# A change to a kernel

A Trainium2 kernel in raw Bass. Each change is traced through the code before it is run; then its result is given, and at the end why.

## The inputs

The reference program's inputs, by name, type and shape:

~~~text
x: float32 [1250, 1024]
src: int32 [40000]
dst: int32 [40000]
L0_gnn_W: float32 [1024, 1024]
L0_gnn_b: float32 [1024]
L0_ffn_Wm: float32 [1024, 1024]
L0_ffn_bm: float32 [1024]
L0_ffn_expert_emb: float32 [128, 16]
L0_ffn_W1: float32 [16, 128, 64]
L0_ffn_b1: float32 [16, 64]
L0_ffn_W2: float32 [16, 64, 128]
L0_ffn_b2: float32 [16, 128]
L0_ffn_Wo: float32 [1024, 1024]
L0_ffn_bo: float32 [1024]
L1_gnn_W: float32 [1024, 1024]
L1_gnn_a: float32 [1, 2048]
L1_ffn_router_w: float32 [1024, 8]
L1_ffn_w1: float32 [1024, 512]
L1_ffn_b1: float32 [512]
L1_ffn_w2: float32 [512, 1024]
L1_ffn_b2: float32 [1024]
L2_gnn_W: float32 [1024, 1024]
L2_gnn_b: float32 [1024]
L2_ffn_W_in: float32 [1024, 512]
L2_ffn_b_in: float32 [512]
L2_ffn_W_out: float32 [512, 1024]
L2_ffn_b_out: float32 [1024]
L3_gnn_rms_w: float32 [1024]
L3_gnn_W_down: float32 [1024, 256]
L3_gnn_Wl: float32 [256, 256]
L3_gnn_Wr: float32 [256, 256]
L3_gnn_att: float32 [4, 64]
L3_gnn_W_up: float32 [256, 1024]
L3_ffn_sg_w: float32 [256, 1024]
L3_ffn_su_w: float32 [256, 1024]
L3_ffn_sd_w: float32 [1024, 256]
L3_ffn_router_w: float32 [8, 1024]
L3_ffn_routing_bias: float32 [8]
L3_ffn_wg: float32 [8, 256, 1024]
L3_ffn_wu: float32 [8, 256, 1024]
L3_ffn_wd: float32 [8, 1024, 256]
~~~

## The kernel

This version passes the check below. Parts that the changes do not touch are left out, as marked.

~~~python
from contextlib import ExitStack
import concourse.bass as bass
from concourse import mybir
F32 = mybir.dt.float32
F16 = mybir.dt.float16
BF16 = mybir.dt.bfloat16
U16 = mybir.dt.uint16
I32 = mybir.dt.int32
ALU = mybir.AluOpType
ACT = mybir.ActivationFunctionType
AX_X = mybir.AxisListType.X
RMAX = bass.bass_isa.ReduceOp.max
P = 128
# ... lines 14 to 18 left out
HID = 256
EDGES = 40000
T = -(-NODES // P)
NP = T * P
# ... lines 23 to 34 left out
R = 32
WINS = NP // R + 2
# ... lines 37 to 41 left out
def ds(i, n=1):
    return bass.ds(i, n)
def wait(e, sem, value):
    if isinstance(value, int) and value <= 0:
# ... lines 46 to 64 left out
def program(nc, A, out):
    xl_table = nc.dram_tensor("xl_table", (NP, HID), F32).ap()
    xr_table = nc.dram_tensor("xr_table", (WINS * R, HID), F32).ap()
# ... lines 68 to 72 left out
    with ctx:
# ... lines 74 to 245 left out
        tab_f = tab.bitcast(F32).rearrange("p (t s n) -> p t s n", s=2, n=HID)
# ... lines 247 to 278 left out
        att_col = area("weights", [2], F32)
# ... lines 280 to 284 left out
        step_no = area("adj", [R], F32)
        sides = area("adj", [R, 4], F32)
        row_in = area("adj", [R], F32)
# ... lines 288 to 297 left out
        inverse = area("adj", [NP // R], F32)
# ... lines 299 to 331 left out
        before = area("bias", [P], F16)
# ... lines 333 to 390 left out
        s_bias = sem("bias_loaded")
# ... lines 392 to 437 left out
        s_tab = sem("table_split")
        s_table = sem("tables_stored")
# ... lines 440 to 513 left out
        SPLIT = n - sum(l[4] * max(1, l[5] // HALF) for l in LOADS if isinstance(l[3], str))
        def load_weights(e, store, first, end):
# ... lines 516 to 520 left out
            for name, dram, high, low, blocks, columns, free in LOADS[begin:names.index(end) if end else None]:
# ... lines 522 to 527 left out
                skipped = n - sum(l[4] * max(1, l[5] // HALF) for l in LOADS[:names.index(name)] if isinstance(l[3], str))
                def body(h, name=name, n=n, skipped=skipped, high=high, low=low, src=src, width=width, per=per):
                    for b in range(2):
                        k, c = (h, b * width) if per == 2 else (h * 2 + b, 0)
                        m = n + h * 2 + b
                        part = (slice(None), ds(k, 1), slice(c, c + width))
# ... lines 534 to 536 left out
                        if store and isinstance(low, str) and low == "max":
                            e.tensor_reduce(high[:, h * 2 + b:h * 2 + b + 1], flat, AX_X, ALU.max,
                                            apply_absolute_value=True).then_inc(s_w, 1)
                        elif store and isinstance(low, str):
# ... lines 541 to 562 left out
        def wait_own(e, what, value):
            wait(e, what, value)
            if not isinstance(value, int):
# ... lines 566 to 571 left out
        EX0 = GU0 + K
        def load_part(e, store, at, src, row, c, high, low):
            later = at - (EX0 + 12)
            b = later % 4 if later >= 0 else at % 2
            nth = at // 2 if later < 0 else later // 4 + ((EX0 + 12) // 2 if b < 2 else 0)
            if store:
                e.wait_ge(s_stage[b], (nth + 1) * 16)
                e.tensor_copy(high, parts[b]).then_inc(s_wh, 1)
                e.wait_ge(s_wh, at + 1 - GU0 + SPLIT)
                e.tensor_tensor(low, parts[b], high, ALU.subtract).then_inc(s_w, 1)
            else:
                if later in (2, 3):
                    e.wait_ge(s_gu, U3)
                else:
                    e.wait_ge(s_w, at - (1 if later < 2 else 3))
                e.dma_start(parts[b], src[:, row, c:c + HALF]).then_inc(s_stage[b], 16)
        gu_src = A["L3_gu"].rearrange("(k p) n -> p k n", p=P)
        dn_src = A["L3_down"].rearrange("(k p) n -> p k n", p=P)
        def load_shared(e, store):
            for k in range(K):
                load_part(e, store, GU0 + k, gu_src, E3 * K + k, 0, gu_h[:, 1, k, :], gu_l[:, 1, k, :])
        def load_shared_down(e, store):
            for part in range(4):
                k, c = part // 2, part % 2 * HALF
                load_part(e, store, EX0 + 12 * E3 + part, dn_src, E3 * 2 + k, c, dn_all[0][:, k, c:c + HALF], dn_all[1][:, k, c:c + HALF])
        def load_expert(e, store, n, first=0, end=12):
            side = n % 3
            if store and first == 0 and n >= 3:
                done = e.value_load(meta[0:1, TILES + n - 3:TILES + n - 2], min_val=1, max_val=TILES)
                e.wait_ge(s_tgu, done)
                e.sem_inc(s_met, 1)
            elif store and first == 0:
                e.wait_ge(*((s_gu, U3) if n else (s_out, 11 * T)))
            for part in range(first, min(end, K)):
                load_part(e, store, EX0 + 12 * n + part, gu_src, n * K + part, 0, gu_h[:, side, part, :], gu_l[:, side, part, :])
            if store and end > K and n >= 3:
                e.wait_ge(s_y, done)
                e.sem_inc(s_met, 1)
            for part in range(max(first - K, 0), end - K):
                k, c = part // 2, part % 2 * HALF
                load_part(e, store, EX0 + 12 * n + K + part, dn_src, n * 2 + k, c, dn_h[:, side, k, c:c + HALF], dn_l[:, side, k, c:c + HALF])
        def tiles(e, body, drain):
            middle = e.value_load(meta[0:1, TILES + 8:TILES + 9], min_val=8, max_val=TILES // 2 - 3)
            for j in range(2):
                body((0, 0), j, lambda back: back <= j)
            with e.Fori(0, middle) as h:
                for j in range(2):
                    body((h, 1), j, lambda back: True)
            for j in range(2):
                body((middle, 1), j, lambda back: back >= 0)
            for j in range(drain):
                body((middle, 2), j, lambda back: back > j)
            return middle
        def tile(i, j, back=0, each=1, more=0):
            return i[0] * (2 * each) + ((i[1] * 2 + j - back) * each + more)
        def visits(e, body, drain):
            middle = e.value_load(blocks_i[0:1, 0:1], min_val=NC // U - 2, max_val=NC * WINS // U)
            for j in range(U):
                body((0, 0), j, lambda back: back <= j)
            with e.Fori(0, middle) as h:
                for j in range(U):
                    body((h, 1), j, lambda back: True)
            for j in range(U):
                body((middle, 1), j, lambda back: back >= 0 or j < U - 1)
            for j in range(drain):
                body((middle, 2), j, lambda back: back > j)
            return middle
        def visit(i, j, back=0):
            return i[0] * U + (i[1] * U + j - back)
        def count(i, j, back, each, more):
            return i[0] * (each * U) + ((i[1] * U + j - back) * each + more)
        def uses(i):
            return i[0] * 64 + (i[1] + 1) * 64
        block = ctx.enter_context(nc.Block())
        @block.sync
        def _(sp):
            sp.dma_start(edge_i[0:EP, 0, :], A["src"]).then_inc(s_edges, 16)
            sp.dma_start(edge_i[0:EP, 1, :], A["dst"]).then_inc(s_edges, 16)
            sp.dma_start(span_i[0:NC, :], A["dst_chunks"]).then_inc(s_edges, 16)
            sp.wait_ge(s_pad, 1)
# ... lines 652 to 671 stand in the diff
            sp.reg_mov(chunk, 0)
            sp.reg_mov(again, 0)
            def load_visit(i, j, live):
                c = sp.snap(chunk, min_val=0, max_val=NC + U - 1)
                k = sp.snap(again, min_val=0, max_val=WINS)
                base = sp.value_load(visits_i[0:1, ds(c * 3)], min_val=0, max_val=NP)
                times = sp.value_load(visits_i[0:1, ds(c * 3 + 1)], min_val=1, max_val=WINS)
                column = sp.value_load(visits_i[0:1, ds(c * 3 + 2)], min_val=0, max_val=NC - 1)
                start = sp.snap((base + k * R).with_bounds(min_val=0, max_val=NP), min_val=0, max_val=NP)
# ... lines 681 to 691 stand in the diff
                    if not h and not a:
                        sp.wait_ge(s_norm, 1)
                    sp.dma_start(sums[a * R:(a + 1) * R, :, h * (HID // 4):(h + 1) * (HID // 4)],
                                 state[h * R:(h + 1) * R, a:a + 4 * (T - 1) + 1:4, 0:HID // 4]).then_inc(s_sums, 16)
            load_shared(sp, False)
            load_expert(sp, False, 0)
            load_expert(sp, False, 1, 0, 2)
            sp.wait_ge(s_placed, 2 * T * 16)
            for b in range(2):
                sp.dma_start(slots_f[b], slot_table[b * P:(b + 1) * P, :]).then_inc(s_slots[b], 16)
            load_expert(sp, False, 1, 2)
            for n in range(2, E3):
                load_expert(sp, False, n)
            load_shared_down(sp, False)
            with sp.Fori(0, T - 1) as i:
                sp.wait_ge(s_add, i * 2 + (T + 2))
                sp.dma_start(out[ds(i * P, P), :], x[:, ds(i), :].rearrange("p a n -> p (a n)")).then_inc(s_store, 16)
            sp.wait_ge(s_add, 3 * T)
            sp.dma_start(out[(T - 1) * P:NODES, :], x[0:LAST, T - 1, :]).then_inc(s_store, 16)
            sp.wait_ge(s_store, 16 * T)
        @block.gpsimd
        def _(pool):
            pool.memset(x[:, T - 1, :], 0.0).then_inc(s_pad, 1)
            pool.memset(ident[:, :], 0.0)
            pool.memset(ones[:, :], 1.0)
            pool.memset(one16[:, :], 1.0)
            pool.memset(eps[:, 0:1], LN_EPS)
            pool.memset(eps[:, 1:2], LN_EPS * RMS_EPS)
            pool.memset(nothing, 0.0)
            pool.memset(xhat[:, :], 0.0)
            pool.memset(visit_f[0:NC + U, 0:1], float(NP))
            pool.memset(visit_f[0:NC + U, 1:2], 1.0)
            pool.memset(visit_f[0:NC + U, 2:3], float(NC - 1))
            def count(to, pattern, base=0, channel_multiplier=0):
                return pool.iota(to, pattern, base=base, channel_multiplier=channel_multiplier,
                                 allow_small_or_imprecise_dtypes=True)
            count(win_lo[:, :], [[P, T]])
            count(win_neg[:, :], [[-P, T]])
            count(chunk_no[:, :], [[0, 1]], channel_multiplier=1)
            count(rank[:, :], [[-1, 16]], base=16)
            count(part_i[:, 0:1], [[0, 1]], channel_multiplier=1)
            count(numbers, [[1, 11]], channel_multiplier=11)
            count(src_row, [[1, NP]])
            count(dst_row, [[1, P]]).then_inc(s_pool, 1)
            pool.wait_ge(s_pool, 1)
            pool.affine_select(out=ident[:, :], in_=ident[:, :], compare_op=ALU.not_equal, fill=1.0, base=0,
                               pattern=[[-1, P]], channel_multiplier=1).then_inc(s_pool, 1)
            pool.wait_ge(s_pool, 2)
            pool.tensor_copy(identb[:, :], ident[:, :])
            pool.tensor_copy(ident16[:, :], ident[:, :]).then_inc(s_const, 1)
            pool.wait_ge(s_hits, 1)
            pool.partition_all_reduce(hit_all[0:NC, :], hit[0:NC, :], NC, RMAX).then_inc(s_hits, 1)
            load_weights(pool, True, "L0_gnn_W", "L0_ffn_Wm")
            pool.wait_ge(s_most, 3)
            pool.partition_all_reduce(hit_all[:, 0:1], span[:, 0:1], P, RMAX).then_inc(s_most, 1)
            load_weights(pool, True, "L0_ffn_Wm", "L1_ffn_w1")
            pool.wait_ge(s_mins, 1)
            pool.partition_all_reduce(low2_all[:, :], low2[:, :], P, RMAX).then_inc(s_mins, 1)
            load_weights(pool, True, "L1_ffn_w1", "maxima_in")
            load_weights(pool, True, "L2_gnn_W_a", "L2_ffn_W_in")
            pool.memset(magic[:, :], ROUND).then_inc(s_pool, 1)
            pool.wait_ge(s_pool, 3)
            load_weights(pool, True, "L2_ffn_W_in", "L3_gnn_W_up")
            pool.wait_ge(s_max, 1)
            pool.partition_all_reduce(x_max_all[:, :], x_max[:, 0:1], P, RMAX).then_inc(s_max, 1)
            load_weights(pool, True, "L3_gnn_W_up", None)
            pool.wait_ge(s_max, 3)
            pool.partition_all_reduce(h_max_all[:, :], h_max1[:, :], P, RMAX).then_inc(s_max, 1)
            pool.wait_ge(s_coef, 3 * T)
            count(row_no, [[R, WINS]], channel_multiplier=1)
            count(win_no, [[R, WINS]])
            count(step_no, [[1, R]])
            pool.wait_ge(s_up, 3 * K + 6 * F // P + 6)
            pool.wait_ge(s_lr, T)
            pool.memset(before, 1.0)
            pool.memset(ones16, 1.0)
            pool.memset(upto, 1.0)
            count(tile_no, [[1, TILES]]).then_inc(s_pool, 1)
            pool.wait_ge(s_pool, 4)
            pool.affine_select(out=before, in_=before, compare_op=ALU.is_gt, fill=0.0, base=0, pattern=[[1, P]], channel_multiplier=-1)
            pool.affine_select(out=upto, in_=upto, compare_op=ALU.is_ge, fill=0.0, base=0, pattern=[[1, 8], [-1, 8]], channel_multiplier=0)
            pool.memset(state[:, :, HID // 4:HID // 4 + 1], 1.0)
            pool.memset(state[:, NP // R:WINS, 0:HID // 4], 0.0)
# ... lines 775 to 781 stand in the diff
                pool.sem_inc(s_met, 1)
                for q in range(CHUNK):
                    pool.indirect_dma_start(xl_got[j][0:EP, q, :], None, xl_table[:, :],
                                            bass.IndirectOffsetOnAxis(ap=idx_got[j][0:EP, q:q + 1], axis=0),
                                            bounds_check=NP - 1).then_inc(s_got[j], 16)
            visits(pool, gather, 0)
            pool.wait_ge(s_sums, 16 * 16)
            load_shared(pool, True)
            load_expert(pool, True, 0)
            pool.wait_ge(s_route, 3)
            for k in range(2):
                for t in range(T):
                    pool.indirect_dma_start(slot_table[:, :], bass.IndirectOffsetOnAxis(ap=place_i[:, k * T + t:k * T + t + 1], axis=0),
                                            rows_f[:, t, :], None, bounds_check=TILES * P - 1).then_inc(s_placed, 16)
            for n in range(1, E3):
                load_expert(pool, True, n)
            load_shared_down(pool, True)
            pool.wait_ge(s_w, EX0 + 12 * E3 + 4)
            done = pool.value_load(meta[0:1, TILES + 6:TILES + 7], min_val=1, max_val=TILES)
            pool.wait_ge(s_ys, done * 16)
            pool.sem_inc(s_met, 1)
            for i in range(T):
                pool.indirect_dma_start(y_lo[i], None, slot_table[:, :], bass.IndirectOffsetOnAxis(ap=place_i[:, i:i + 1], axis=0),
                                        bounds_check=TILES * P - 1).then_inc(s_ylo, 16)
            middle = pool.value_load(meta[0:1, TILES + 8:TILES + 9], min_val=8, max_val=TILES // 2 - 3)
            pool.wait_ge(s_ys, middle * 32 + 64)
            pool.sem_inc(s_met, 1)
            for i in range(T):
                if i >= 4:
                    pool.wait_ge(s_add, T + 2 * (i - 4) + 2)
                pool.indirect_dma_start(y_hi[i], None, slot_table[:, :], bass.IndirectOffsetOnAxis(ap=place_i[:, T + i:T + i + 1], axis=0),
                                        bounds_check=TILES * P - 1).then_inc(s_yhi[i % 4], 16)
        @block.scalar
        def _(act):
            def store_window(w):
                wait_own(act, s_adj, w + 1)
                for c, (a, n) in enumerate(THIRD):
                    last = act.activation(adj[:, ds(w, 1), a:a + n], bank[:, c, 0:n], ACT.Copy,
                                          accum_out=deg3[:, ds(w, 1), c])
                last.then_inc(s_adj_free, 1)
            def std_of(i, base):
                wait_own(act, s_mv, base + i + 1)
                act.activation(std[:, :], mv[:, 1:2], ACT.Sqrt, bias=eps[:, 0:1]).then_inc(s_std, 1)
            def std3_of(i, base):
                wait_own(act, s_mv, base + i + 1)
                act.activation(std[:, :], mv[:, 1:2], ACT.Sqrt, scale=1.0 + RMS_EPS, bias=eps[:, 1:2]).then_inc(s_std, 1)
            def keep_turned_high(i, base):
                wait_own(act, s_turned, base + i + 1)
                act.activation(xT_h[:, :, ds(i * P, P)], ps_turn, ACT.Copy).then_inc(s_turn_h, 1)
            def project_scaled(i, j, idx, scale):
                wait_own(act, s_out, idx * T + i + 1)
                act.activation(h_h[:, ds(i), :], ps_out[j], ACT.Copy, scale=scale[:, ds(i)]).then_inc(s_hh, 1)
            for name, at, n in (("L0_ffn_bm", 0, K), ("L0_ffn_b1", K, K), ("L1_ffn_b1", 2 * K, F // P),
                                ("L2_ffn_b_in", 2 * K + F // P, F // P)):
                act.dma_start(cols[:, at:at + n], A[name]).then_inc(s_cols, 16)
            wait_own(act, s_const, 1)
            act.dma_start(number_table, numbers).then_inc(s_visits_out, 16)
            act.dma_start(slot_table.rearrange("(n p) d -> p n d", p=P), xhat[:, :].unsqueeze(1).broadcast_to([P, TILES, DIM])).then_inc(s_visits_out, 16)
            act.sem_inc(s_adj_free, 1)
            singles(act, T, store_window, first=0)
            wait_own(act, s_most, 1)
            act.dma_start(dst_table, dst16[0:NC, :]).then_inc(s_visits_out, 16)
            act.dma_start(visit_table, visit_i[0:NC + U, :]).then_inc(s_visits_out, 16)
            wait_own(act, s_most, 2)
            act.activation(dinv_in[:, :], deg_in[:, :], ACT.Sqrt, bias=ones[:, 0:1]).then_inc(s_sq, 1)
            std_of(0, 0)
            keep_turned_high(0, 0)
            def norm_project(i, j, more=True):
                if more:
                    std_of(i + 1, 0)
                    keep_turned_high(i + 1, 0)
                project_scaled(i, j, 0, dinv_in)
            pairs(act, T - 2, norm_project, first=0)
            norm_project(T - 2, 0)
            norm_project(T - 1, 1, False)
            def row_high(w):
                if not (isinstance(w, int) and w == 0):
                    wait_own(act, s_rowt, 2 * w)
                act.activation(row_h, adj[:, ds(w), :], ACT.Copy).then_inc(s_row_h, 1)
            def coef_high(w, j):
                wait_own(act, s_rowt, 2 * w + 1)
                if not isinstance(w, int) or w >= 2:
                    wait_own(act, s_cnt, 3 * w - 3)
                act.activation(coef_h[j], bank[:, 6:8, :].bitcast(F16)[:, :, 0:5 * P], ACT.Copy).then_inc(s_coef_h, 1)
            def keep_before(i, base):
                if not (isinstance(i, int) and i == 0):
# ... lines 868 to 871 left out
            act.dma_start(bias[:, 0:DIM], A["L0_gnn_b"].partition_broadcast(P)).then_inc(s_bias, 16)
# ... lines 873 to 883 left out
            act.dma_start(bias[:, 0:DIM], A["L0_ffn_bo"].partition_broadcast(P)).then_inc(s_bias, 16)
# ... lines 885 to 940 left out
            act.dma_start(bias[:, 0:DIM], A["L1_gnn_a"][:, 0:DIM].partition_broadcast(P)).then_inc(s_bias, 16)
            act.dma_start(work[:, 0:DIM], A["L1_gnn_a"][:, DIM:2 * DIM].partition_broadcast(P)).then_inc(s_bias, 16)
# ... lines 943 to 955 left out
            def coef1_high(i, j):
                wait_own(act, s_cz, i + 1)
                if not isinstance(i, int) or i >= 2:
# ... lines 959 to 975 left out
            act.dma_start(bias[:, 0:DIM], A["L1_ffn_b2"].partition_broadcast(P)).then_inc(s_bias, 16)
# ... lines 977 to 994 left out
            act.dma_start(bias[:, 0:DIM], A["L2_gnn_b"].partition_broadcast(P)).then_inc(s_bias, 16)
# ... lines 996 to 1004 left out
            def coef2_high(i, j):
                if not isinstance(i, int) or i >= 2:
# ... lines 1007 to 1012 left out
            def gather2(i, j, more=True):
                if more:
                    coef2_high(i + 1, 1 - j)
                if not (isinstance(i, int) and i == 0):
# ... lines 1017 to 1023 left out
            act.dma_start(bias[:, 0:DIM], A["L2_ffn_b_out"].partition_broadcast(P)).then_inc(s_bias, 16)
# ... lines 1025 to 1045 left out
            act.dma_start(att, A["L3_gnn_att"].partition_broadcast(P)).then_inc(s_bias, 16)
# ... lines 1047 to 1059 left out
            def weigh(i, j, live):
# ... lines 1061 to 1068 left out
                if live(3):
                    wait_own(act, s_pv, visit(i, j, 2))
                    for h in range(4):
                        rows = slice(h * R, (h + 1) * R)
# ... lines 1073 to 1082 left out
            for h in range(4):
                for a in range(2, 4):
                    act.dma_start(sums[a * R:(a + 1) * R, :, h * (HID // 4):(h + 1) * (HID // 4)],
                                  state[h * R:(h + 1) * R, a:a + 4 * (T - 1) + 1:4, 0:HID // 4]).then_inc(s_sums, 16)
# ... lines 1087 to 1137 left out
        def _(dve):
# ... lines 1139 to 1248 left out
            def next_norm(i, tail, before=None):
                stats(i, (tail + 1) * T, i + (tail * T + 1))
                if before and not (isinstance(i, int) and i == 0):
# ... lines 1252 to 1255 left out
            dve.wait_ge(s_bias, 16)
# ... lines 1257 to 1354 left out
            dve.wait_ge(s_bias, 32)
# ... lines 1356 to 1363 left out
            dve.wait_ge(s_bias, 64)
            def project1(i, j):
                dve.wait_ge(s_hh, i + (T + 1))
                if not isinstance(i, int) or i >= 1:
# ... lines 1368 to 1451 left out
            dve.wait_ge(s_bias, 80)
# ... lines 1453 to 1471 left out
            dve.wait_ge(s_bias, 96)
# ... lines 1473 to 1484 left out
                dve.tensor_reduce(x_max[0:rows, 1:2], xhat[0:rows, :], AX_X, ALU.max, apply_absolute_value=True).then_inc(s_xm, 1)
                dve.wait_ge(s_xm, i + 2)
                dve.tensor_tensor(x_max[0:rows, 0:1], x_max[0:rows, 0:1], x_max[0:rows, 1:2], ALU.max)
            coef2_low(0, 0)
            dve.memset(x_max[:, :], 0.0).then_inc(s_xm, 1)
            def gather2(i, j, more=True):
                if more:
                    coef2_low(i + 1, 1 - j)
                dve.wait_ge(s_out, i + (7 * T + 1))
                dve.scalar_tensor_tensor(x[:, ds(i), :], ps_out[j], dinv_out[:, ds(i)], x[:, ds(i), :], ALU.mult, ALU.add).then_inc(s_upd, 1)
                next_norm(i, 4)
                if more:
                    largest(i)
            pairs(dve, T - 2, gather2)
            gather2(T - 2, 0)
            gather2(T - 1, 1, False)
            largest(T - 1, LAST)
            dve.memset(spacer[:, 0:1], 0.0).then_inc(s_max, 1)
            dve.wait_ge(s_max, 2)
            link(dve.tensor_scalar(x_max_all[:, :], x_max_all[:, :], 1e-8, None, ALU.max))
            dve.tensor_scalar(x_step[:, :], x_max_all[:, :], 1.0 / 32767.0, None, ALU.mult)
            link(dve.reciprocal(x_quant[:, :], x_max_all[:, :]))
            link(dve.tensor_scalar(x_quant[:, :], x_quant[:, :], 32767.0, None, ALU.mult))
            dve.tensor_scalar(up_scale[:, :], w_step[:, 0:F // P], x_step[:, :], None, ALU.mult)
            dve.wait_ge(s_turn, 6 * T)
            def quantised_low(k):
                dve.wait_ge(s_q_h, k + 1)
                dve.scalar_tensor_tensor(hT_l[:, k, :], xT_f[:, k, :], -ROUND, hT_h[:, k, :], ALU.add, ALU.subtract).then_inc(s_q_l, 1)
            for k in range(K):
                dve.tensor_scalar(xT_f[:, k, :], xT_f[:, k, :], x_quant[:, :], ROUND, ALU.mult, ALU.add).then_inc(s_q, 1)
                if k:
                    quantised_low(k - 1)
            quantised_low(K - 1)
            dve.wait_ge(s_bias, 112)
            def add_bias(i):
                dve.tensor_tensor(x[:, ds(i), :], x[:, ds(i), :], bias[:, 0:DIM].unsqueeze(1), ALU.add).then_inc(s_xb, 1)
            singles(dve, T, add_bias, first=0)
            dve.wait_ge(s_xb, T)
            for f in range(F // P):
                for c, (a, n) in enumerate(THIRD):
                    u = f * 3 + c
                    dve.wait_ge(s_up_free, 3 * K + 3 * F // P + u + 1)
                    last = dve.tensor_reduce(h_max[:, u:u + 1], hid_f[:, f, a:min(a + n, NODES)], AX_X, ALU.max, apply_absolute_value=True)
            link(last)
            dve.tensor_reduce(h_max1[:, :], h_max[:, :], AX_X, ALU.max).then_inc(s_max, 1)
            dve.wait_ge(s_max, 4)
            link(dve.tensor_scalar(h_max_all[:, :], h_max_all[:, :], 1e-8, None, ALU.max))
            link(dve.reciprocal(h_quant[:, :], h_max_all[:, :]))
            dve.tensor_scalar(h_max_all[:, :], h_max_all[:, :], 1.0 / 32767.0, None, ALU.mult)
            link(dve.tensor_scalar(h_quant[:, :], h_quant[:, :], 32767.0, None, ALU.mult))
            link(dve.tensor_scalar(h_scale[:, :], w_step[:, F // P:], h_max_all[:, :], None, ALU.mult))
            for f in range(F // P):
                link(dve.tensor_scalar(hid_f[:, f, :], hid_f[:, f, :], h_quant[:, :], ROUND, ALU.mult, ALU.add))
                dve.tensor_scalar(hid_f[:, f, :], hid_f[:, f, :], -ROUND, h_scale[:, f:f + 1], ALU.add, ALU.mult).then_inc(s_hq, 1)
                if f:
                    dve.wait_ge(s_hq_h, f)
                    dve.tensor_tensor(fT[1][:, f - 1, :], hid_f[:, f - 1, :], fT[0][:, f - 1, :], ALU.subtract).then_inc(s_hq_l, 1)
            dve.wait_ge(s_hq_h, F // P)
            dve.tensor_tensor(fT[1][:, F // P - 1, :], hid_f[:, F // P - 1, :], fT[0][:, F // P - 1, :], ALU.subtract).then_inc(s_hq_l, 1)
            def out2(i, j):
                dve.wait_ge(s_out, i + (8 * T + 1))
                dve.tensor_tensor(x[:, ds(i), :], ps_out[j], x[:, ds(i), :], ALU.add).then_inc(s_upd, 1)
                next_norm(i, 5, keep_turned_low)
            pairs(dve, T, out2)
            keep_turned_low(T - 1, 6 * T)
            for f in range(2):
                for c, (a, n) in enumerate(THIRD):
                    dve.wait_ge(s_up_h, 3 * K + 3 * F // P + f * 3 + c + 1)
                    dve.tensor_tensor(xdT[1][:, f, a:a + n], bank[:, c, 0:n], xdT[0][:, f, a:a + n], ALU.subtract).then_inc(s_up_free, 1)
            dve.wait_ge(s_visits_in, 16)
            link(dve.tensor_copy(visits_f[0:1, :], visits_i[0:1, 1:3 * NC - 1:3]))
            link(dve.tensor_reduce(inverse[0:1, 0:1], visits_f[0:1, :], AX_X, ALU.add))
            link(dve.tensor_scalar(inverse[0:1, 1:2], inverse[0:1, 0:1], float(U - 1 - 2 * U), None, ALU.add))
            link(dve.tensor_copy(blocks_i[0:1, 1:2], inverse[0:1, 1:2]))
            link(dve.tensor_scalar(blocks_i[0:1, 0:1], blocks_i[0:1, 1:2], 3, None, ALU.logical_shift_right))
            dve.sem_inc(s_blocks, 1)
            dve.wait_ge(s_bias, 128)
            own_z = view(work, 0, [2, HID], F32)
            att_2 = att.unsqueeze(1).broadcast_to([P, 2, HID])
            for i in range(0, T, 2):
# ... lines 1565 to 1570 stand in the diff
                link(dve.tensor_reduce(e_self[:, two, :], own_z.rearrange("p t (h d) -> p t h d", d=64), AX_X, ALU.add))
            dve.wait_ge(s_aux, 1)
            dve.wait_ge(s_bias, 144)
            for f in range(2):
                for half in range(2):
                    rows = slice(half * 64, (half + 1) * 64)
                    last = dve.tensor_scalar(att_neg[rows, f, (2 * f + half) * R:(2 * f + half + 1) * R], att_col[rows, f:f + 1].broadcast_to([64, R]),
                                             -1.0, None, ALU.mult)
            last.then_inc(s_att, 1)
            link(dve.tensor_scalar(residue_i, part_i[:, 0:1], R - 1, None, ALU.bitwise_and))
            link(dve.tensor_copy(residue[:, 0:1], residue_i))
            dve.tensor_scalar(sides[:, :, 0], step_no, residue[:, 0:1], AWAY, ALU.is_gt, ALU.mult)
            dve.tensor_scalar(sides[:, :, 1], step_no, residue[:, 0:1], AWAY, ALU.is_le, ALU.mult)
            dve.tensor_scalar(sides[:, :, 2], step_no, residue[:, 0:1], None, ALU.is_le)
            dve.tensor_scalar(sides[:, :, 3], step_no, residue[:, 0:1], None, ALU.is_gt)
            link(dve.tensor_scalar(row_in, step_no, residue[:, 0:1], float(R), ALU.is_gt, ALU.mult))
            link(dve.tensor_scalar(row_in, row_in, residue[:, 0:1], None, ALU.add))
            for h in range(4):
                for a in range(P // R):
                    last = dve.tensor_scalar(least[h * R:(h + 1) * R, a:a + 4 * (T - 1) + 1:4], e_self[a * R:(a + 1) * R, :, h], -1.0, None, ALU.mult)
            link(last)
            window = [dve.alloc_register(f"window{j}") for j in range(U)]
            def prepare(i, j):
                dve.wait_ge(s_in[j], uses(i))
                dve.sem_inc(s_met, 1)
                first = dve.value_load(first_got[j][0:1, 0:1], min_val=0, max_val=NP)
                w, m = dve.snap(first >> 5), dve.snap(first & (R - 1))
                dve.reg_mov(window[j], w)
                dve.tensor_copy(side[j].unsqueeze(1), sides[:, ds(m), :])
                dve.tensor_tensor(row_now[j], row_in[:, ds(m)], win_no[:, ds(w)], ALU.add).then_inc(s_rows, 1)
                dve.tensor_scalar(by_row[j % 4][0:2 * R, :], dst_got[j][0:2 * R, :], row_no[0:2 * R, ds(w)], None, ALU.is_equal).then_inc(s_rows, 1)
                dve.wait_ge(s_rows, count(i, j, 0, 2, 1))
                dve.tensor_scalar(away[j % 4], dst_got[j], row_now[j], AWAY, ALU.not_equal, ALU.mult)
            def update_state(i, j, back):
                v = (j - back) % U
                w = dve.snap(window[v], min_val=0, max_val=WINS - 2)
                if i[1] == 0 and j == back:
                    dve.wait_ge(s_init, 16 * 16)
                    dve.wait_ge(s_aux, 1)
                dve.wait_ge(s_ext, visit(i, j, back - 1))
                dve.tensor_tensor(added[v % 2], weighed[v].unsqueeze(1).broadcast_to([P, 2, HID // 4 + 1]),
                                  side[v][:, 2:4].unsqueeze(2).broadcast_to([P, 2, HID // 4 + 1]), ALU.mult).then_inc(s_state, 1)
                dve.wait_ge(s_state, count(i, j, back, 2, 1))
                for a in range(2):
                    last = dve.scalar_tensor_tensor(state[:, ds(w + a), :], state[:, ds(w + a), :], decay[v][:, a:a + 1], added[v % 2][:, a:a + 1, :],
                                                    ALU.mult, ALU.add)
                last.then_inc(s_state, 1)
            def visit_minima(i, j, back):
                v = (j - back) % U
                w = dve.snap(window[v], min_val=0, max_val=WINS - 2)
                wait(dve, s_p, visit(i, j, back + 1))
                dve.wait_ge(s_sc, visit(i, j, back - 1))
                dve.sem_inc(s_met, 1)
                dve.tensor_tensor_reduce(masked[v % 2], bank[:, 4 + v % 2, 0:SPAN], away[v % 4], 1.0, BIG, ALU.add, ALU.min, least_in[v % 2]).then_inc(s_least, 1)
                wait(dve, s_now, visit(i, j, back))
                dve.wait_ge(s_least, count(i, j, back, 4, 1))
                dve.scalar_tensor_tensor(least_two[v], side[v][:, 0:2], least_in[v % 2], least[:, ds(w, 2)], ALU.add, ALU.min).then_inc(s_least, 1)
                dve.wait_ge(s_least, count(i, j, back, 4, 2))
                dve.tensor_tensor(drop[v], least_two[v], least[:, ds(w, 2)], ALU.subtract).then_inc(s_least, 1)
                dve.tensor_tensor_reduce(least_sides, least_two[v], side[v][:, 0:2], 1.0, BIG, ALU.add, ALU.min, least_now[v]).then_inc(s_least, 1)
                dve.wait_ge(s_least, count(i, j, back, 4, 3))
                dve.tensor_scalar(least[:, ds(w, 2)], least_two[v], 0.0, None, ALU.add).then_inc(s_now, 1)
            def attend(i, j, live):
                if live(4):
                    update_state(i, j, 4)
                if live(-1):
                    prepare((i[0], i[1] + (j + 1) // U), (j + 1) % U)
                if live(0):
                    dve.wait_ge(s_fifth, visit(i, j, -1))
                    dve.tensor_tensor(leaky[j % 2], bank[:, j % 2 * 2:j % 2 * 2 + 2, 0:SPAN], leaky[j % 2], ALU.max).then_inc(s_lk, 1)
                if live(1):
                    visit_minima(i, j, 1)
                if live(2):
                    dve.wait_ge(s_pth, visit(i, j, 1))
                    dve.tensor_tensor(pT_l[j % 2][0:EP], bank[0:EP, 6, :], pT_h[j % 2][0:EP], ALU.subtract).then_inc(s_ptl, 1)
            prepare((0, 0), 0)
            middle = visits(dve, attend, 4)
            dve.wait_ge(s_state, middle * (2 * U) + 4 * U)
            link(dve.tensor_scalar(inverse, state[:, 0:NP // R, HID // 4], 1e-16, None, ALU.add))
            link(dve.reciprocal(inverse, inverse))
            dve.tensor_tensor(state[:, 0:NP // R, 0:HID // 4], state[:, 0:NP // R, 0:HID // 4], inverse.unsqueeze(2).broadcast_to([P, NP // R, HID // 4]),
# ... lines 1652 to 1761 left out
        def _(pe):
# ... lines 1763 to 1821 left out
            def norm_project(i, j, more=True):
                if isinstance(i, int) and i == 0:
                    pe.wait_ge(s_w, PARTS["L0_gnn_W"])
                    pe.wait_ge(s_adj_free, T + 1)
                if not isinstance(i, int) or i >= 2:
# ... lines 1827 to 1847 left out
            def gathered_counts(i, j, n_low, between, late, after):
                for half in range(2):
                    to, at = bank[:, 2 * j + half, :], slice(half * HALF, (half + 1) * HALF)
# ... lines 1851 to 1865 left out
            def turn_before(i, base):
                if not (isinstance(i, int) and i == 0):
# ... lines 1868 to 1870 left out
            def gather0(i, j, more=True):
                if isinstance(i, int) and i < 2:
# ... lines 1873 to 1884 left out
            def up_unit(f, c, base, lhs, rhs, blocks, terms=((0, 0), (1, 0), (0, 1))):
                a, n = THIRD[c]
                if isinstance(f, int) and f == 0:
# ... lines 1888 to 1891 left out
                product(bank[:, c, 0:n], lhs, lambda k, b: rhs(k, b, slice(a, a + n)), 0, blocks, blocks, terms).then_inc(s_up, 1)
# ... lines 1893 to 1954 left out
            def out0(i, j):
                if not isinstance(i, int) or i >= 2:
# ... lines 1957 to 1976 left out
            def gather1(i, j):
                if isinstance(i, int) and i < 2:
# ... lines 1979 to 1993 left out
            def up1(f):
                for c in range(3):
                    if not isinstance(f, int):
# ... lines 1997 to 2007 left out
            def out1(i, j):
                if not isinstance(i, int) or i >= 2:
# ... lines 2010 to 2026 left out
            def gather2(i, j):
                if isinstance(i, int) and i < 2:
# ... lines 2029 to 2079 left out
            def project3(i, j):
                if not isinstance(i, int) or i >= 2:
# ... lines 2082 to 2084 left out
            pe.wait_ge(s_tab, T)
            pe.wait_ge(s_blocks, 1)
            pe.wait_ge(s_att, 1)
            def attend(i, j, live):
                if live(0):
                    wait(pe, s_lk, visit(i, j, 1))
                    pe.wait_ge(s_rows, count(i, j, 0, 2, 2))
                    for f in range(2):
                        to = bank[:, j % 2 * 2 + f, 0:SPAN]
                        pe.matmul(to, xr_h[j][0:2 * R, f * P:(f + 1) * P], by_row[j % 4][0:2 * R, :], start=True, stop=False)
                        pe.matmul(to, xr_l[j][0:2 * R, f * P:(f + 1) * P], by_row[j % 4][0:2 * R, :], start=False, stop=False)
# ... lines 2096 to 2139 left out
            def out3(i, j):
                if not isinstance(i, int) or i >= 2:
# ... lines 2142 to 2144 left out
                if not isinstance(i, int) or i >= 2:
# ... lines 2146 to 2223 left out
_INS = ['x', 'src', 'dst', 'dst_chunks', 'L0_gnn_W', 'L0_gnn_b', 'L0_ffn_Wm', 'L0_ffn_bm', 'L0_ffn_expert_emb', 'L0_ffn_W1', 'L0_ffn_b1',
        'L0_ffn_W2', 'L0_ffn_b2', 'L0_ffn_Wo', 'L0_ffn_bo', 'L1_gnn_W', 'L1_gnn_a', 'L1_ffn_router_w', 'L1_ffn_w1', 'L1_ffn_b1',
        'L1_ffn_w2', 'L1_ffn_b2', 'L2_ffn_b_in', 'L2_gnn_WT', 'L2_gnn_b', 'L2_ffn_W_in', 'L2_ffn_W_inT', 'L2_ffn_W_out', 'L2_ffn_b_out',
        'dst_row', 'L3_gnn_rms_w', 'L3_gnn_W_down', 'L3_gnn_Wl', 'L3_gnn_Wr', 'L3_gnn_att', 'L3_gnn_att_col', 'L3_gnn_W_up', 'L3_gu', 'L3_down',
        'L3_ffn_router_wT', 'L3_ffn_routing_bias']
def kernel(**inputs):
# ... lines 2230 to 2235 left out
    laid["L3_gnn_att_col"] = _np.ascontiguousarray(laid["L3_gnn_att"].reshape(2, P).T)
# ... lines 2237 to 2262 left out
~~~

## The check

Each version is built for the chip and then run in the instruction-level simulator with its race detector on. The run must end, and the outputs must be finite and agree with the reference within bounds. A version can fail by a data race, a semaphore race, a deadlock, NaN or inf, wrong values, a read of memory that it has not written, or a refusal by the build. The simulator fills memory that was never written with NaN and refuses most reads of bytes that still belong to an earlier tile.

## Change 1, to the kernel above

~~~diff
--- before.py
+++ after.py
@@ -652,20 +652,20 @@
             sp.dma_start(x[:, 0:T - 1, :], A["x"][0:(T - 1) * P, :].rearrange("(t p) n -> p t n", p=P)).then_inc(s_x, 16)
             sp.dma_start(x[0:LAST, T - 1, :], A["x"][(T - 1) * P:NODES, :]).then_inc(s_x, 16)
             load_weights(sp, False, "L0_gnn_W", None)
-            def store_tables(i):
-                sp.wait_ge(s_tab, i + 1)
-                sp.dma_start(xl_table[ds(i * P, P), :], tab_f[:, ds(i), 0, :].rearrange("p a n -> p (a n)")).then_inc(s_table, 16)
-                sp.dma_start(xr_table[ds(i * P, P), :], tab_f[:, ds(i), 1, :].rearrange("p a n -> p (a n)")).then_inc(s_table, 16)
-            for i in range(T):
-                store_tables(i)
-            sp.dma_start(att_col, A["L3_gnn_att_col"]).then_inc(s_bias, 16)
+            def table_of(table, i):
+                return table[i * P:(i + 2) * P, :].rearrange("(a p) n -> p a n", p=P)
+            for i in range(0, T, 2):
+                sp.wait_ge(s_tab, i + 2)
+                sp.dma_start(table_of(xl_table, i), tab_f[:, i:i + 2, 0, :]).then_inc(s_table, 16)
+                sp.dma_start(table_of(xr_table, i), tab_f[:, i:i + 2, 1, :]).then_inc(s_table, 16)
             sp.wait_ge(s_aux, 1)
             sp.dma_start(xr_table[NP:WINS * R, :], leaky[0][0:2 * R, 0, 0:HID]).then_inc(s_table, 16)
-            for h in range(4):
-                for a in range(P // R):
+            sp.dma_start(att_col, A["L3_gnn_att_col"]).then_inc(s_bias, 16)
+            def set_state(j):
+                for n in (2 * j, 2 * j + 1):
+                    h, a = n // 4, n % 4
                     sp.dma_start(state[h * R:(h + 1) * R, a:a + 4 * (T - 1) + 1:4, 0:HID // 4],
                                  lr[a * R:(a + 1) * R, :, h * (HID // 4):(h + 1) * (HID // 4)]).then_inc(s_init, 16)
-            sp.wait_ge(s_table, 16 * (2 * T + 1))
             sp.wait_ge(s_blocks, 1)
             chunk = sp.alloc_register("chunk")
             again = sp.alloc_register("again")
@@ -681,11 +681,15 @@
                 wait(sp, s_pv, visit(i, j, U - 1))
                 sp.dma_start(idx_got[j][0:EP, :], A["src"][:, ds(column * CHUNK, CHUNK)]).then_inc(s_in[j], 16)
                 sp.dma_start(dst_got[j], dst_table[ds(column), :].partition_broadcast(P)).then_inc(s_in[j], 16)
+                if isinstance(i[0], int) and i[0] == 0 and i[1] == 0 and j == 0:
+                    sp.wait_ge(s_table, 16 * (T + 1))
                 sp.dma_start(xr_got[j][0:2 * R, :], xr_table[ds((start >> 5) * R, 2 * R), :]).then_inc(s_in[j], 16)
                 sp.dma_start(first_got[j][0:1, :], number_table.rearrange("p (a n) -> (p a) n", n=1)[ds(start), :]).then_inc(s_in[j], 16)
                 done = sp.snap((k + 65 - times) >> 6)
                 sp.reg_mov(chunk, c + done)
                 sp.reg_mov(again, (k + 1) * (1 - done))
+                if isinstance(i[0], int) and i[0] == 0 and i[1] == 0:
+                    set_state(j)
             visits(sp, load_visit, 0)
             for h in range(4):
                 for a in range(2):
@@ -775,7 +779,7 @@
             pool.memset(least, 0.0)
             pool.memset(leaky[0][0:2 * R, 0, 0:HID], 0.0)
             pool.memset(att_neg, 0.0).then_inc(s_aux, 1)
-            pool.wait_ge(s_table, 16 * (2 * T + 1))
+            pool.wait_ge(s_table, 16 * (T + 1))
             pool.wait_ge(s_blocks, 1)
             def gather(i, j, live):
                 pool.wait_ge(s_in[j], uses(i))
@@ -1565,6 +1569,8 @@
                 two = slice(i, i + 2)
                 dve.wait_ge(s_tabh, i + 2)
                 dve.tensor_tensor(tab_l[:, two], lr[:, two, :].rearrange("p t (s n) -> p t s n", s=2), tab_h[:, two], ALU.subtract).then_inc(s_tab, 2)
+            for i in range(0, T, 2):
+                two = slice(i, i + 2)
                 link(dve.tensor_tensor(own_z, lr[:, two, 0:HID], lr[:, two, HID:2 * HID], ALU.add))
                 link(dve.scalar_tensor_tensor(own_z, own_z, 0.2, own_z, ALU.mult, ALU.max))
                 link(dve.tensor_tensor(own_z, own_z, att_2, ALU.mult))
~~~

### Trace

1. Hunks in order.
   - sp, lines 652-671: T pairs of one-tile table stores become T/2 pairs of two-tile stores (`table_of`; `tab_f`, `xl_table`, `xr_table`, `s_tab`, `s_table`). `att_col` (`s_bias`) moves behind the pad store. The 16 state DMAs become `set_state(j)` (`lr`, `state`, `s_init`). The wait `s_table, 16 * (2 * T + 1)` goes.
   - `load_visit`: a wait of `16 * (T + 1)` before the first `xr_got` load, and `set_state(j)` at the end of each first-block trip.
   - pool: its `s_table` constant changes.
   - dve: the `own_z` / `e_self` work leaves the `tab_l` loop for a loop of its own.

2. Shapes of the new stores. `table[i * P:(i + 2) * P, :].rearrange("(a p) n -> p a n", p=P)` gives [128, 2, 256], row a*128+p. `tab_f[:, i:i + 2, 0, :]` is [128, 2, 256], with partitions in dim 0 and tiles and columns as element steps inside the row, the form that the Trainium skill's SBUF page requires. For i=0 tile 0 goes to rows 0..127 and tile 1 to 128..255, as in the old stores. For i=T-2 the rows end at T*128=NP, inside both tables. An odd T would run over, but dve already slices `two = slice(i, i + 2)` over `range(0, T, 2)` and adds 2 to `s_tab` per trip, and `pairs(dve, T, out2)` takes tiles in twos. T is even.

3. Are both tiles split when a store is issued? dve waits `s_tabh, i + 2` and then issues the `tab_l` subtract with `.then_inc(s_tab, 2)`. sp waits `s_tab, i + 2`: 2 after the first trip, 4 after the second, T after the last. High halves are covered through `s_tabh`, low halves by the completing instruction itself. Closed.

4. Count on `s_table`. T/2 trips of two DMAs are T DMAs, plus the pad, T+1 in all: 16*(T+1). The full total is waited for, so partial counts from several DMAs cannot satisfy it early, the hazard that the skill's DMA page describes for a shared semaphore. Both visible waits use the new total.

5. Does anything read the tables before that wait? Pool's indirect reads of `xl_table` follow its own wait. On sp, the first `xr_table` read is trip j=0, and the new wait stands directly in front of it. Its condition is `i[0] == 0 and i[1] == 0 and j == 0`; `visits` calls `body((0, 0), j, ...)` first, so it holds exactly once. Trips j=1..7, the `Fori` body and the tail come later on sp, behind that wait. The pad rows NP..NP+63 are in the same total.

6. The pad DMA reads `leaky[0]`. Could it be overwritten while it is read? dve's `leaky` write comes in `attend`, after `prepare`, which waits `s_in[j], uses(i)` = 64. That 64 needs the j=0 `xr_got` load, issued only after `s_table` is full, pad included. The PE work of that visit waits on `s_rows`, which also comes from `prepare`. Other writers of `leaky` stand in lines left out; the printed chain orders dve's.

7. Two loads now go ahead of the `s_table` wait: `idx_got[0]` and `dst_got[0]`. Do their sources exist? They read `A["src"]`, and `dst_table`, stored far earlier. Neither reads the new tables. Could either destination share bytes with `tab`, still being read by the table stores? The area lines are left out, so this cannot be settled; no printed line shows an overlap. The j=0 `first_got` and `xr_got` loads stay behind the wait.

8. `s_init` total. The shift by 3 that forms `blocks_i` from visits over U gives U=8. `set_state(j)` takes n=2j and 2j+1: j=0 gives 0 and 1, j=3 gives 6 and 7, j=7 gives 14 and 15. With h=n//4, a=n%4 all sixteen pairs occur once: 16*16, the value in `dve.wait_ge(s_init, 16 * 16)`. The guard excludes the loop (`h` is a register) and the tail.

9. Can that wait deadlock? dve reaches it at visit j=4, back=4, and needs sp to have passed trip j=7. Inside trips 0..7 sp waits `s_pv` for j-7, at most 0, which `wait` treats as non-positive; only the `s_table` wait remains. `s_table` needs `s_tab` = T, produced by dve's first loop before any attend work, and `s_aux`, produced by pool before its own `s_table` wait. No cycle.

10. State bytes. The DMAs write slots a, a+4, up to 4T-1 at columns 0..63. Pool's memsets touch column 64 and slots `NP // R` = 4T upward, so they are disjoint. All sixteen DMAs still follow sp's waits on `s_tab` T and `s_aux`. The printed in-place state update follows the full `s_init` wait. `lr` is only read there.

11. `s_bias`. act contributes eight loads: 16, 32, 48, 64, 80, 96, 112, 128 with `att`. `att_col` makes 144. Could it meet the 128 wait in place of `att`? sp issues it after `s_tab` reaches T, and dve raises `s_tab` only after `dve.wait_ge(s_bias, 128)` has passed. It also waits for `s_aux`, which pool raises without waiting for the 144. No semaphore race, no cycle.

12. dve reorder. In the second loop `own_z` is written from `lr`, and every step including the reduce is wrapped in `link`, so each reuse of `own_z` follows its previous read, as before. `e_self` is read by the `least` lines after the whole loop. Formerly `s_tab` = T implied that all but the last pair of `e_self` was done; now it implies none. Does sp or PE lean on this? PE also waits `s_att`, raised after the loop. sp's loads were already unordered with the last pair's reads of `att` and `own_z`, so those whole buffers gain no new kind of overlap; early slices of `lr` are also read by state DMAs that no load waits for. Engine legality: the operations are unchanged.

13. Weighing. Counts, guards, shapes and waits close. The riskiest new access is the j=0 `xr_table` load, closed by `sp.wait_ge(s_table, 16 * (T + 1))` just before it. The residue is a possible overlay of `idx_got[0]` or `dst_got[0]` with `tab`, which no printed line shows. The forecast is a pass.

Verdict before the run: it passes the check (chance of passing: 83 in 100).

### Result

The version passed the check. It also gave the right result on a Trainium2 chip.

## Why change 1 passed

A near version failed with a semaphore race:

~~~text
SemaphoreRace: SP (I-443) increments semaphore 139:bias_loaded from 112 to 128 and is not ordered after DVE (I-10487)'s wait for it >= 112, which can be met by Activation (I-6653) (incremented it to 112) and also by this update: on hardware the wait may pass after either.
~~~

From that version to this one:

~~~diff
--- before.py
+++ after.py
@@ -655,11 +655,11 @@
             def table_of(table, i):
                 return table[i * P:(i + 2) * P, :].rearrange("(a p) n -> p a n", p=P)
-            sp.dma_start(att_col, A["L3_gnn_att_col"]).then_inc(s_bias, 16)
-            sp.wait_ge(s_aux, 1)
-            sp.dma_start(xr_table[NP:WINS * R, :], leaky[0][0:2 * R, 0, 0:HID]).then_inc(s_table, 16)
             for i in range(0, T, 2):
                 sp.wait_ge(s_tab, i + 2)
                 sp.dma_start(table_of(xl_table, i), tab_f[:, i:i + 2, 0, :]).then_inc(s_table, 16)
                 sp.dma_start(table_of(xr_table, i), tab_f[:, i:i + 2, 1, :]).then_inc(s_table, 16)
+            sp.wait_ge(s_aux, 1)
+            sp.dma_start(xr_table[NP:WINS * R, :], leaky[0][0:2 * R, 0, 0:HID]).then_inc(s_table, 16)
+            sp.dma_start(att_col, A["L3_gnn_att_col"]).then_inc(s_bias, 16)
             def set_state(j):
                 for n in (2 * j, 2 * j + 1):
~~~

The easiest place to break was the semaphore `s_bias`, which two queues raise: the Activation queue for eight bias loads up to 128, and SP once, for `att_col`. DVE waits on rising totals, up to `dve.wait_ge(s_bias, 128)` and then 144. If SP's 16 can arrive early, it stands in for a load that has not landed.

The line that keeps it right is `sp.wait_ge(s_tab, i + 2)` in the store loop, now ahead of the `att_col` load. DVE raises `s_tab` only with the `tab_l` subtract, which it issues after its waits for 112 and 128 have passed. So SP's increment can only be the ninth.

In the near version `att_col` was issued before that loop, straight after `load_weights(sp, False, "L0_gnn_W", None)`, with no `s_tab` wait in front. The message shows the result: SP's update from 112 to 128 is not ordered after DVE's wait for 112, which either it or Activation's update can meet. On the other side of that wait stands `add_bias`, reading `bias`, so a stale bias row was possible. The pad store moved too, but the message names only `bias_loaded`.

The trace in hindsight. The forecast was right. Step 11 decided it: it asked whether `att_col` could meet an earlier `s_bias` wait and closed it with `s_tab`. It tested only 128; the message's wait is for 112, which precedes 128 on DVE, so the same line covers it.

Step 12 is right in "Formerly `s_tab` = T implied that all but the last pair of `e_self` was done": the reduces for those pairs were issued, and being linked also finished, before the last `tab_l` subtract. Its claim "now it implies none" holds too, since the whole first loop now precedes them.

Step 7 rested on left-out area lines, step 6 partly on unseen `leaky` writers; the clean run settles both for the simulator.

To carry over. When a DMA that increments a semaphore shared by two queues is moved, check for every smaller-valued wait on that semaphore that some wait before its issue follows that wait or the increments it counts. Here the `s_tab` wait did that for `s_bias`.
